# A change to a kernel

A Trainium2 kernel in raw Bass. Each change is traced through the code before it is run; then its result is given, and at the end why.

## The inputs

The reference program's inputs, by name, type and shape:

~~~text
x: float32 [50000, 128]
src: int32 [12500]
dst: int32 [12500]
edge_attr_2: float32 [12500, 2]
L0_gnn_W1: float32 [256, 256]
L0_gnn_b1: float32 [256]
L0_gnn_W2: float32 [512, 256]
L0_gnn_b2: float32 [256]
L0_gnn_W3: float32 [512, 128]
L0_gnn_b3: float32 [128]
L1_gnn_Wl: float32 [3, 2, 128]
L1_gnn_bl: float32 [3, 128]
L1_gnn_W: float32 [3, 128, 128]
L1_gnn_b: float32 [3, 128]
~~~

## The kernel

This version passes the check below. Parts that the changes do not touch are left out, as marked.

~~~python
import concourse.bass as bass
from concourse import mybir
from contextlib import ExitStack
N = 50000
E = 12500
D = 128
H = 256
P = 128
DT, DR = 4, 128
DB = DT * DR
PAIRS = (N // DB + 1) // 2
TAIL_T, TAIL_R = 3, 112
ST, SR = 4, 112
SB = ST * SR
EP = -(-E // SB) * SB
BLOCKS = EP // SB
COLS = EP // SR
assert COLS == SR and BLOCKS % 2 == 0
assert (2 * PAIRS - 1) * DB + TAIL_T * TAIL_R == N
PAD_NODE = N + EP
TAB_ROWS = N + EP + 2
ZERO_ROW = EP
CHUNK = EP // 8
INIT_COLS = -(-TAB_ROWS // P)
EPS = 1e-5
SLOPE = 0.01
MAGIC = float(0x5F3759DF)
NEWTON = 3
RSQRT_LINKS = 2 + 3 * NEWTON
LN_LINKS = 3 + RSQRT_LINKS
L1, L2, L3, L4, L5, G1, G2, G3 = range(8)
PHASES = 8
HIDDEN = (L1, L2, L3, L4)
GIN = (G1, G2, G3)
PARTS = {"check": 1, "flag": 2, "sort": 3, "runs0": 4, "runs1": 5, "rows": 6, "columns": 7,
         "coefficients": 28}
CHUNKS = 8
SORT_CHUNK = 8 * SR
SORT_CHUNKS = EP // SORT_CHUNK
assert EP % SORT_CHUNK == 0
PLACE = 2.0 ** -14
assert EP < 1 / PLACE
def gnn_kernel(nc, x, x_turned, src, dst, attr_t, w1, b1, w2, b2, w3, b3, wl, bl, wg, bg, out):
    f32, bf16, i32 = mybir.dt.float32, mybir.dt.bfloat16, mybir.dt.int32
    ALU = mybir.AluOpType
    ACT = mybir.ActivationFunctionType
    ctx = ExitStack()
    with ctx:
        def sb(name, shape, dt=f32):
            return ctx.enter_context(nc.sbuf_tensor(name, shape, dt))
        def sem(name):
            return ctx.enter_context(nc.semaphore(name))
        def sems(name):
            return [sem(f"{name}{q}") for q in range(2)]
        def dram(name, shape, dt=f32):
            return nc.dram_tensor(name, shape, dt, kind="Internal").ap()
        def wait(eng, s, count):
            if not (isinstance(count, int) and count <= 0):
                eng.wait_ge(s, count)
# ... lines 60 to 68 left out
        state_x = dram("state_x", (BLOCKS, P, 2, SB))
        res_x = dram("res_x", (2, BLOCKS, P, SB))
        ident = sb("ident", [P, P])
        w1_s = sb("w1_s", [P, 2, H])
        w2_s = sb("w2_s", [P, 4, H])
        w3_s = sb("w3_s", [P, 4, D])
        wg_s = sb("wg_s", [P, 3, D])
        wl_s = sb("wl_s", [3, 3, D])
        b1_s = sb("b1_s", [P, 2])
        b2_s = sb("b2_s", [P, 2])
        b3_s = sb("b3_s", [P, 1])
        bg_s = sb("bg_s", [P, 3])
        ones = sb("ones", [1, CHUNK])
        zero_rows = sb("zero_rows", [P, H])
        keep = sb("keep", [P, EP], bf16)
        dst_chunk = sb("dst_chunk", [P, CHUNK + 1], i32)
        rank_row = sb("rank_row", [1, 2, CHUNK])
        init_i = sb("init_i", [P, 1], i32)
        init_f = sb("init_f", [P, 1])
        node_init = sb("node_init", [P, INIT_COLS, 2])
        rows_i = sb("rows_i", [SR, 3, COLS], i32)
        rows_f = sb("rows_f", [SR, 4, COLS])
        cols_f = sb("cols_f", [SR, 4, COLS])
        slot_i = sb("slot_i", [SR, COLS], i32)
        slot_f = sb("slot_f", [SR, COLS])
        tmp = sb("tmp", [SR, 4, COLS])
# ... lines 95 to 110 left out
        flag_row = sb("flag_row", [1, COLS])
        flag_f = sb("flag_f", [1, 1])
        flag_i = sb("flag_i", [1, 1], i32)
        rs_a = sb("rs_a", [P, COLS])
        rs_b = sb("rs_b", [P, COLS])
        x_t = [[sb(f"x_t{q}{v}", [P, DB]) for v in range(2)] for q in range(2)]
        h_t = [[sb(f"h_t{q}{v}", [P, 2, DB]) for v in range(2)] for q in range(2)]
        z_t = [sb(f"z_t{q}", [P, DB]) for q in range(2)]
        y_rows = [sb(f"y_rows{q}", [P, DT, D]) for q in range(2)]
        y_t = [sb(f"y_t{q}", [P, DB]) for q in range(2)]
        u_t = [sb(f"u_t{q}", [P, DB]) for q in range(2)]
        g_t = [[sb(f"g_t{q}{v}", [P, DB]) for v in range(2)] for q in range(2)]
        g_rows = [[sb(f"g_rows{g}{q}", [P, DT, D]) for q in range(2)] for g in range(2)]
        z2_t = [sb(f"z2_t{q}", [P, DB]) for q in range(2)]
        out_rows = [sb(f"out_rows{q}", [P, DT, D]) for q in range(2)]
        stats = sb("stats", [P, 2 * DT, 6])
        mean_var = sb("mean_var", [P, 2 * DT, 2])
        rstd = sb("rstd", [P, 2 * DT])
        ln_a = sb("ln_a", [P, 2 * DT])
        ln_b = sb("ln_b", [P, 2 * DT])
        got = [sb(f"got{q}", [SR, ST, H]) for q in range(2)]
        scaled = [sb(f"scaled{q}", [SR, ST, H]) for q in range(2)]
        state = [sb(f"state{q}", [P, 2, SB]) for q in range(2)]
        res = [sb(f"res{q}", [P, SB]) for q in range(2)]
        agg = [sb(f"agg{q}", [P, 2, SB]) for q in range(2)]
        new = [sb(f"new{q}", [P, 2, SB]) for q in range(2)]
        lin = [sb(f"lin{q}", [P, SB]) for q in range(2)]
        msg = [sb(f"msg{q}", [P, SB]) for q in range(2)]
        attr = [sb(f"attr{q}", [3, SB]) for q in range(2)]
        new_rows = [sb(f"new_rows{q}", [SR, ST, H]) for q in range(2)]
        mm = [[ctx.enter_context(nc.psum_tensor(f"mm{q}{i}", [P, 512], f32)) for i in range(2)]
              for q in range(2)]
        ga = [ctx.enter_context(nc.psum_tensor(f"ga{i}", [P, 512], f32)) for i in range(2)]
        tr = [ctx.enter_context(nc.psum_tensor(f"tr{i}", [P, 512], f32)) for i in range(2)]
        weights_in = sem("weights_in")
        scratch_in = sem("scratch_in")
        pads_set = sem("pads_set")
        pads_in = sem("pads_in")
        ident_zero, ident_set = sem("ident_zero"), sem("ident_set")
        chunk_in, keep_done = sem("chunk_in"), sem("keep_done")
        rank_done, rank_out = sem("rank_done"), [sem(f"rank_out{q}") for q in range(2)]
        init_set, init_out = sem("init_set"), sem("init_out")
        rows_in, rows_cast = sem("rows_in"), sem("rows_cast")
        cols_t, cols_done = sem("cols_t"), sem("cols_done")
        dve_link = sem("dve_link")
        slot_made, index_made = sem("slot_made"), sem("index_made")
        scattered, tab_got = sems("scattered"), sems("tab_got")
        staged, out_staged = sem("staged"), sem("out_staged")
        stats_set = sem("stats_set")
        tab_read = sem("tab_read")
        coef_made = sem("coef_made")
        pe_left, act_left, dve_left = sem("pe_left"), sem("act_left"), sem("dve_left")
        x_loaded = [sems(f"x_loaded{q}") for q in range(2)]
        violations_made, violations_summed, flag_made = sem("violations_made"), sem("violations_summed"), sem("flag_made")
        flag_summed = sem("flag_summed")
        pre_in, pre_out = sems("pre_in"), sems("pre_out")
        sort_cols_in, sort_chunk_in, sort_chunk_read = sem("sort_cols_in"), sem("sort_chunk_in"), sem("sort_chunk_read")
        sort_iota, sort_link, sort_differences, sort_counted = (
            sem("sort_iota"), sem("sort_link"), sem("sort_differences"), sem("sort_counted"))
        sort_placed, sort_staged, sort_scattered = sem("sort_placed"), sem("sort_staged"), sem("sort_scattered")
        sort_rows_in, sort_cast, sort_stored = sem("sort_rows_in"), sem("sort_cast"), sem("sort_stored")
        layer_mm, h_ready = sem("layer_mm"), sem("h_ready")
        y_mm, z_ready, z_turned, ln1_done = sem("y_mm"), sem("z_ready"), sem("z_turned"), sem("ln1_done")
        y_turned, y_t_ready = sem("y_turned"), sem("y_t_ready")
        g_mm, u_ready, g_ready = sem("g_mm"), sem("u_ready"), sem("g_ready")
        g_turned, g_rows_ready = sem("g_turned"), sem("g_rows_ready")
        z2_ready, z2_turned, ln2_done = sem("z2_ready"), sem("z2_turned"), sem("ln2_done")
        ln1_link, ln2_link, ln_slot_link = sem("ln1_link"), sem("ln2_link"), sem("ln_slot_link")
        y_stored, out_stored = sems("y_stored"), sems("out_stored")
        g_stored = [sems(f"g_stored{g}") for g in range(2)]
        got_in, own_in, attr_in = sems("got_in"), sems("own_in"), sems("attr_in")
        state_in, res_in = sems("state_in"), sems("res_in")
        scale_done, turned, copied, scanned = sem("scale_done"), sem("turned"), sem("copied"), sem("scanned")
        summed = sem("summed")
        mm_done, lin_done, new_half, new_ready = sem("mm_done"), sem("lin_done"), sem("new_half"), sem("new_ready")
        back_turned, rows_ready = sem("back_turned"), sem("rows_ready")
        state_out, res_out, rows_out, out_scattered = (
            sems("state_out"), sems("res_out"), sems("rows_out"), sems("out_scattered"))
        block = ctx.enter_context(nc.Block())
        PADS = 4 + 2 + EP // CHUNK + 2
        flat = lambda t: t[:, :, :].rearrange("p j f -> p (j f)")[:, 0:SORT_CHUNK]
        sort_dst, sort_place, sort_diff, sort_less = flat(got[0]), flat(got[1]), flat(scaled[0]), flat(scaled[1])
        sort_iota_i = flat(new_rows[0]).bitcast(i32)
        edge_cols = state[0][:SR, 0, :].rearrange("p (t w) -> p t w", w=4)
        edge_rows = state[1][:SR, 0, :].rearrange("t (p w) -> t p w", w=4)
        def if_unsorted(eng):
            eng.wait_ge(flag_made, 1)
            return eng.If(eng.value_load(flag_i[0:1, 0:1]) > 0)
        def dense_blocks(k):
            if isinstance(k, int) and k == PAIRS - 1:
                return [(0, DT, DR), (1, TAIL_T, TAIL_R)]
            return [(0, DT, DR), (1, DT, DR)]
        def dense_view(table, k, q, tiles, rows):
            if tiles == DT:
                whole = table[0:(2 * PAIRS - 1) * DB, :]
                return whole.rearrange("(b j p) f -> b p j f", p=DR, j=DT)[2 * k + q]
            return table[N - tiles * rows:N, :].rearrange("(j p) f -> p j f", p=rows)
        def dense_run(eng, first, n, body):
            steps = list(range(first, first + n))
            def alone():
                k = steps.pop(0)
                body(k, k % 2, k // 2)
# ... lines 213 to 221 left out
            while steps:
                alone()
        class Step:
            def __init__(self, i, par):
                self.i, self.par = i, par
            def block(self, lag):
                par, half = (self.par - lag) % 2, self.i + (self.par - lag) // 2
                b = 2 * half + par
                if isinstance(b, int) and not 0 <= b < BLOCKS:
                    return None
                return b, par, half
        def phase_run(eng, body, more=0):
            peeled = 2 if more else 1
            for s in range(-1, 2 * peeled):
                body(Step(s // 2, s % 2))
            with eng.Fori(peeled, BLOCKS // 2 - 1) as i:
                body(Step(i, 0))
                body(Step(i, 1))
            for s in range(BLOCKS - 2, BLOCKS + 2 + more):
                body(Step(s // 2, s % 2))
        def dma_count(per_block, phase, half):
            before = sum(per_block.get(p, 0) for p in range(phase)) * (BLOCKS // 2)
            return 16 * (before + per_block[phase] * (half + 1))
        GOT = {p: 4 for p in range(PHASES)} | {L1: 1}
        ONCE_L1_G1 = {L1: 1, G1: 1}
        STATE = {L2: 1, L3: 1, L4: 1, L5: 1, G2: 1, G3: 1}
        STATE_OUT = {L1: 1, L2: 1, L3: 1, L4: 1, G1: 1, G2: 1}
        RES = {L5: 1, G3: 1}
        ROWS_OUT = {p: 1 for p in range(G3)}
        GIN_ONCE = {G1: 1, G2: 1, G3: 1}
        def schedule(dense, phase, part):
            k = 0
            for what, upto in PARTS.items():
                dense(k, upto - k)
                k = upto
                part(what)
            dense(k, PAIRS + 1 - k)
            for p in range(PHASES):
                phase(p)
        class Turnstile:
            def __init__(self, eng, mine):
                self.eng, self.mine, self.n = eng, mine, 0
# ... lines 264 to 269 left out
        def _(sp):
# ... lines 271 to 281 left out
            ):
                with nc.allow_non_contiguous_dma(reason="a few hundred words of biases"):
                    sp.dma_start(tile, view).then_inc(weights_in, 16)
            row = lambda a: a.rearrange("(a n) -> a n", a=1)
            square = lambda a: a.rearrange("(t p) -> t p", p=SR)
# ... lines 287 to 308 left out
            def dst_rows():
                sp.dma_start(rows_i[:, 0, :], square(dst_x[1:1 + EP])).then_inc(rows_in, 16)
                sp.dma_start(rows_i[:, 1, :], square(dst_x[2:2 + EP])).then_inc(rows_in, 16)
            def put_ranks(c):
                sp.wait_ge(rank_done, c + 1)
                sp.dma_start(row(rank_x[c * CHUNK:(c + 1) * CHUNK]),
                             rank_row[:, c % 2, :]).then_inc(rank_out[c % 2], 16)
# ... lines 316 to 364 left out
            def dense(first, n):
                def body(k, v, half):
                    if isinstance(k, int) and k == 0:
                        load_x(0, 0)
                        load_x(1, 1)
                        return
                    if not isinstance(k, int) or k < PAIRS - 1:
                        load_x(k + 1, 1 - v)
                    p = k - 1
                    for q, tiles, rows in dense_blocks(p):
                        sp.wait_ge(ln1_done, 2 * p + q + 1)
                        sp.dma_start(dense_view(g_tab[0], p, q, tiles, rows),
                                     y_rows[q][:rows, :tiles, :]).then_inc(y_stored[q], 16)
                    for g in range(2):
                        for q, tiles, rows in dense_blocks(p):
                            sp.wait_ge(g_rows_ready, 4 * p + 2 * g + q + 1)
                            sp.dma_start(dense_view(g_tab[1 + g], p, q, tiles, rows),
                                         g_rows[g][q][:rows, :tiles, :]).then_inc(g_stored[g][q], 16)
                    for q, tiles, rows in dense_blocks(p):
                        sp.wait_ge(ln2_done, 2 * p + q + 1)
                        sp.dma_start(dense_view(out, p, q, tiles, rows),
                                     out_rows[q][:rows, :tiles, :]).then_inc(out_stored[q], 16)
                dense_run(sp, first, n, body)
            def phase(ph):
                n0 = ph * BLOCKS
                def rows_of(b, table, base, width):
                    whole = table[base:base + EP, :].rearrange("(b j p) f -> b p j f", j=ST, p=SR)
                    return whole[b]
                def body(s):
                    if at := s.block(-1):
                        b, q, half = at
                        n = n0 + b
                        if ph == G1 and isinstance(b, int) and b < 2:
                            for r in range(2):
                                sp.wait_ge(rows_out[r], dma_count(ROWS_OUT, L5, BLOCKS // 2 - 1))
                        if ph in GIN:
                            wait(sp, turned, n - 1)
                            sp.dma_start(attr[q][:, :], attr_x[:, :].rearrange(
                                "r (b c) -> b r c", c=SB)[b]).then_inc(attr_in[q], 16)
                        if ph == G1:
                            sp.dma_start(scaled[q][:, :, 0:D],
                                         rows_of(b, g_tab[0], N, D)).then_inc(own_in[q], 16)
                        if ph in STATE:
                            if isinstance(b, int) and b < 2:
                                prev = max(p for p in STATE_OUT if p < ph)
                                sp.wait_ge(state_out[q], dma_count(STATE_OUT, prev, BLOCKS // 2 - 1))
                            wait(sp, mm_done, n - 1)
                            parts = 1 if ph in GIN else 2
                            sp.dma_start(state[q][:, 0:parts, :],
                                         state_x[b, :, 0:parts, :]).then_inc(state_in[q], 16)
                        if ph in RES:
                            if isinstance(b, int) and b < 2:
                                sp.wait_ge(res_out[q], dma_count(ONCE_L1_G1, L1 if ph == L5 else G1,
                                                                 BLOCKS // 2 - 1))
                            wait(sp, new_ready, n - 1)
                            sp.dma_start(res[q][:, :], res_x[ph == G3, b]).then_inc(res_in[q], 16)
                    if at := s.block(1):
                        b, q, half = at
                        if ph in ONCE_L1_G1:
                            sp.wait_ge(copied, ((ph == G1) * BLOCKS) + b + 1)
                            sp.dma_start(res_x[ph == G1, b], res[q][:, :]).then_inc(res_out[q], 16)
                        if ph in STATE_OUT:
                            parts = 1 if ph in GIN else 2
                            sp.wait_ge(new_ready, n0 + b + 1)
                            sp.dma_start(state_x[b, :, 0:parts, :],
                                         new[q][:, 0:parts, :]).then_inc(state_out[q], 16)
                    if at := s.block(2):
                        b, q, half = at
                        if ph in ROWS_OUT:
                            sp.wait_ge(rows_ready, n0 + b + 1)
                            if ph in HIDDEN:
                                to = rows_of(b, h_tab[ph % 2], 0, H)
                                sp.dma_start(to, new_rows[q][:, :, :]).then_inc(rows_out[q], 16)
                            else:
                                to = rows_of(b, g_tab[ph - L5], N, D)
                                sp.dma_start(to, new_rows[q][:, :, 0:D]).then_inc(rows_out[q], 16)
                phase_run(sp, body)
            schedule(dense, phase, part)
            for q in range(2):
                sp.wait_ge(out_scattered[q], 16 * 4 * BLOCKS // 2)
                sp.wait_ge(out_stored[q], 16 * PAIRS)
        @block.gpsimd
        def _(pool):
# ... lines 448 to 463 left out
            def gather(to, table, index, done):
                pool.indirect_dma_start(out=to, out_offset=None, in_=table,
                                        in_offset=bass.IndirectOffsetOnAxis(ap=index, axis=0)
                                        ).then_inc(done, 16)
            def scatter(table, index, of, done):
                pool.indirect_dma_start(out=table, in_=of, in_offset=None,
                                        out_offset=bass.IndirectOffsetOnAxis(ap=index, axis=0)
                                        ).then_inc(done, 16)
            def settled(done, count):
                pool.wait_ge(done, count)
                if not isinstance(count, int):
                    pool.tensor_tensor(out=carrier[:, :], in0=carrier[:, :], in1=carrier[:, :], op=ALU.add)
# ... lines 476 to 514 left out
                    def read(q, b):
                        pool.tensor_copy(of_dst[:, bass.ds(ST * b, ST), :], tab_now[q][:, 0:ST, :])
                        return pool.tensor_copy(of_src[:, bass.ds(ST * b, ST), :], tab_now[q][:, ST:2 * ST, :])
# ... lines 518 to 555 left out
            def phase(ph):
# ... lines 557 to 577 left out
                if ph in GIN:
                    for q in range(2):
                        pool.wait_ge((y_stored, g_stored[0], g_stored[1])[ph - G1][q], 16 * PAIRS)
                if ph == G3:
                    for q in range(2):
                        pool.wait_ge(out_stored[q], 16 * PAIRS)
                def body(s):
                    if at := s.block(-1):
                        b, q, half = at
                        if ph in GIN:
                            wait(pool, turned, n0 + b - 1)
                            if ph == G1 and isinstance(b, int) and b < 2:
                                pool.wait_ge(scale_done, G1 * BLOCKS)
                        else:
                            wait(pool, scale_done, n0 + b - 1)
                        pool.tensor_copy(idx_now[q][:, 0:ST], index[:, bass.ds(ST * b, ST)]).then_inc(staged, 1)
                        settled(staged, 2 * BLOCKS + n0 + b + 1)
                        for j in range(ST):
                            gather(got[q][:, j, 0:width], table, idx_now[q][:, j:j + 1], got_in[q])
                    if ph == G3 and (at := s.block(3)):
                        b, q, half = at
                        pool.wait_ge(rows_ready, n0 + b + 1)
                        wait(pool, out_scattered[q], 16 * ST * half)
                        pool.tensor_copy(out_idx[q][:, :], scatter_idx[:, bass.ds(ST * b, ST)]).then_inc(out_staged, 1)
                        pool.wait_ge(out_stored[q], 16 * PAIRS)
                        settled(out_staged, b + 1)
                        for j in range(ST):
                            scatter(out, out_idx[q][:, j:j + 1], new_rows[q][:, j, 0:D], out_scattered[q])
# ... lines 606 to 608 left out
        def _(pe):
            leave = Turnstile(pe, pe_left)
            pe.wait_ge(ident_set, 1)
            pe.wait_ge(weights_in, 160)
            def part(what):
                k = PARTS.get(what) - 1
# ... lines 615 to 632 left out
            def turn_back(to, of, tiles, rows):
                for j in range(tiles):
                    last = pe.transpose(to[:rows, j * D:(j + 1) * D], of[:, j * rows:(j + 1) * rows], ident[:, :])
                return last
            def product(to, weights, moving, cols):
                for i, (w, m) in enumerate(zip(weights, moving)):
                    last = pe.matmul(to[:, 0:cols], w, m, start=i == 0, stop=i == len(weights) - 1)
                return last
            def dense(first, n):
                def body(k, v, half):
# ... lines 643 to 670 left out
                    def gin(g):
                        for q, tiles, rows in prev:
# ... lines 673 to 676 left out
                            else:
                                pe.wait_ge(g_ready, 6 * p + 2 * (g - 1) + q + 1)
                                moving = g_t[q][(g - 1) % 2][:, 0:c]
                            product(ga[q], [wg_s[:, g, :]], [moving], c).then_inc(g_mm, 1)
                    def gin_rows(g):
                        for q, tiles, rows in prev:
# ... lines 683 to 700 left out
                    for q, tiles, rows in mine:
                        pe.wait_ge(z_ready, 2 * k + q + 1)
                        wait(pe, u_ready, 6 * k - 1 + q)
                        turn_back(ga[q], z_t[q], tiles, rows).then_inc(z_turned, 1)
                dense_run(pe, first, n, body)
            def phase(ph):
                n0 = ph * BLOCKS
                def body(s):
                    if at := s.block(0):
                        b, q, half = at
                        n = n0 + b
                        wait(pe, scanned, n)
                        if ph in GIN:
                            pe.wait_ge(attr_in[q], dma_count(GIN_ONCE, ph, half))
                            pe.wait_ge(got_in[q], dma_count(GOT, ph, half))
                            if ph == G1:
                                pe.wait_ge(own_in[q], 16 * (half + 1))
                                wait(pe, copied, BLOCKS + b)
                                turn(ga[1], scaled[q][:, :, 0:D], ST, SR)
                            pe.matmul(ga[0][:, 0:SB], wl_s[:, ph - G1, :], attr[q][:, :], start=True, stop=False)
                            for j in range(ST):
                                last = pe.matmul(ga[0][:, j * SR:(j + 1) * SR], got[q][:, j, 0:D],
                                                 ident[:SR, :SR], start=False, stop=j == ST - 1)
                        else:
                            pe.wait_ge(scale_done, n + 1)
                            if ph == L1:
                                wait(pe, copied, b)
                            for i in range(2):
                                last = turn(ga[i], scaled[q][:, :, i * D:(i + 1) * D], ST, SR)
                        last.then_inc(turned, 1)
                    if at := s.block(1):
                        b, q, half = at
                        n = n0 + b
                        wait(pe, new_ready, n - 1)
                        if ph in GIN:
                            pe.wait_ge(summed, n - G1 * BLOCKS + 1)
                            last = product(mm[q][0], [wg_s[:, ph - G1, :]], [agg[q][:, 1, :]], SB)
                        else:
                            pe.wait_ge(scanned, n + 1)
                            if ph == L1:
                                pe.wait_ge(copied, b + 1)
                                moving, w, k = [res[q][:, :], agg[q][:, 0, :]], w1_s, 2
                            else:
                                pe.wait_ge(state_in[q], dma_count(STATE, ph, half))
                                moving = [state[q][:, 0, :], state[q][:, 1, :], agg[q][:, 0, :], agg[q][:, 1, :]]
                                w, k = (w3_s if ph == L5 else w2_s), 4
                            for i in range(1 if ph == L5 else 2):
                                last = product(mm[q][i], [w[:, r, i * P:(i + 1) * P] for r in range(k)], moving, SB)
                        last.then_inc(mm_done, 1)
                    if at := s.block(2):
                        b, q, half = at
                        n = n0 + b
                        pe.wait_ge(new_ready, n + 1)
                        wait(pe, rows_ready, n)
                        if ph in HIDDEN:
                            turn_back(tr[0], new[q][:, 0, :], ST, SR)
                            last = turn_back(tr[1], new[q][:, 1, :], ST, SR)
                        else:
                            last = turn_back(tr[0], new[q][:, ph == G3, :], ST, SR)
                        last.then_inc(back_turned, 1)
# ... lines 761 to 764 left out
        def _(act):
            leave = Turnstile(act, act_left)
            act.wait_ge(weights_in, 160)
            def part(what):
                if what == "flag":
# ... lines 770 to 772 left out
                    act.wait_ge(flag_summed, 1)
                    act.activation(flag_i[:, :], flag_f[:, :], ACT.Copy).then_inc(flag_made, 1)
                if what == "columns":
                    act.wait_ge(cols_t, 1)
                    act.activation(cols_f[:, :, :].rearrange("p a b -> p (a b)"), mm[0][1][:SR, 0:4 * COLS],
                                   ACT.Copy).then_inc(cols_done, 1)
            def dense(first, n):
                def body(k, v, half):
                    run = not isinstance(k, int) or k < PAIRS
                    fol = not isinstance(k, int) or k > 0
                    mine = dense_blocks(k) if run else []
                    p = k - 1
                    prev = dense_blocks(p) if fol else []
                    def tanh(l, only=(0, 1)):
                        for q, tiles, rows in mine:
                            if q not in only:
                                continue
                            c = tiles * rows
                            act.wait_ge(layer_mm, 8 * k + 2 * l + q + 1)
                            for i in range(2):
                                last = act.activation(h_t[q][l % 2][:, i, 0:c], mm[q][i][:, 0:c], ACT.Tanh,
                                                      bias=(b2_s if l else b1_s)[:, i:i + 1])
                            last.then_inc(h_ready, 1)
                    def linear(g):
                        for q, tiles, rows in prev:
                            c = tiles * rows
                            act.wait_ge(g_mm, 6 * p + 2 * g + q + 1)
                            act.activation(u_t[q][:, 0:c], ga[q][:, 0:c], ACT.Identity,
                                           bias=bg_s[:, g:g + 1]).then_inc(u_ready, 1)
                    def rows_copy(g):
                        for q, tiles, rows in prev:
                            act.wait_ge(g_turned, 4 * p + 2 * g + q + 1)
                            wait(act, g_stored[g][q], 16 * p)
                            act.activation(g_rows[g][q][:rows, :tiles, :].rearrange("p j f -> p (j f)"),
                                           tr[q][:rows, 0:tiles * D], ACT.Copy).then_inc(g_rows_ready, 1)
                    tanh(0)
                    tanh(1, (0,))
                    for q, tiles, rows in prev:
                        act.wait_ge(y_turned, 2 * p + q + 1)
                        act.activation(y_t[q][:, 0:tiles * rows], ga[q][:, 0:tiles * rows],
                                       ACT.Copy).then_inc(y_t_ready, 1)
                    tanh(1, (1,))
                    linear(0)
                    tanh(2)
                    linear(1)
                    rows_copy(0)
                    tanh(3)
                    linear(2)
                    rows_copy(1)
                dense_run(act, first, n, body)
            def phase(ph):
                n0 = ph * BLOCKS
                def body(s):
                    if ph in (L1, G1) and (at := s.block(0)):
                        b, q, half = at
                        act.wait_ge(turned, n0 + b + 1)
                        wait(act, res_out[q], dma_count(ONCE_L1_G1, ph, half - 1))
                        wait(act, mm_done, n0 + b - 1)
                        if ph == G1:
                            wait(act, summed, b - 1)
                        act.activation(res[q][:, :], ga[1][:, 0:SB], ACT.Copy).then_inc(copied, 1)
                    if ph not in GIN and (at := s.block(-1)):
                        b, q, half = at
                        n = n0 + b
                        act.wait_ge(got_in[q], dma_count(GOT, ph, half))
                        wait(act, turned, n - 1)
                        for j in range(ST):
                            w = D if ph == L1 else H
                            last = act.activation(scaled[q][:, j, 0:w], got[q][:, j, 0:w], ACT.Copy,
                                                  scale=coef[:, bass.ds(ST * b + j, 1)])
                        if ph == L1:
                            last = act.activation(scaled[q][:, :, D:2 * D], got[q][:, :, D:2 * D], ACT.Copy)
                        last.then_inc(scale_done, 1)
                    if ph in GIN and (at := s.block(0)):
                        b, q, half = at
                        act.wait_ge(turned, n0 + b + 1)
                        wait(act, scanned, n0 + b - 1)
                        act.activation(msg[q][:, :], ga[0][:, 0:SB], ACT.Relu).then_inc(scale_done, 1)
                    if at := s.block(1):
                        b, q, half = at
                        n = n0 + b
                        if ph in HIDDEN:
                            act.wait_ge(mm_done, n + 1)
                            wait(act, back_turned, n - 1)
                            if not (ph == L1 and isinstance(b, int) and b < 2):
                                count = (dma_count(STATE_OUT, ph, half - 1))
                                act.wait_ge(state_out[q], count)
                            for i in range(2):
                                last = act.activation(new[q][:, i, :], mm[q][i][:, 0:SB], ACT.Tanh,
                                                      bias=(b1_s if ph == L1 else b2_s)[:, i:i + 1])
                            last.then_inc(new_ready, 1)
                        elif ph in GIN:
                            act.wait_ge(mm_done, n + 1)
                            wait(act, new_ready, n - 1)
                            act.activation(lin[q][:, :], mm[q][0][:, 0:SB], ACT.Identity,
                                           bias=bg_s[:, ph - G1:ph - G1 + 1]).then_inc(lin_done, 1)
# ... lines 869 to 874 left out
        def _(dve):
# ... lines 876 to 888 left out
            def layer_norm(blocks, link_sem, index, done_sem, arrived, free):
                count = [index * LN_LINKS]
                def done(instruction):
                    count[0] = count[0] + 1
                    instruction.then_inc(link_sem, 1)
                    dve.wait_ge(link_sem, count[0])
                for q, tiles, rows, bank, to in blocks:
                    arrived(q)
                    for j in range(tiles):
                        last = dve.bn_stats(stats[:rows, q * DT + j, :], bank[:rows, j * D:(j + 1) * D])
                done(last)
                dve.memset(ln_b[:, :], 0.0)
                for q, tiles, rows, bank, to in blocks:
                    for j in range(tiles):
                        last = dve.bn_aggr(mean_var[:rows, q * DT + j, :], stats[:rows, q * DT + j, :])
                done(last)
                w = max(q * DT + tiles for q, tiles, *_ in blocks)
                r = max(rows for _, _, rows, *_ in blocks)
                done(dve.tensor_scalar(rs_a[:r, 0:w], mean_var[:r, 0:w, 1], EPS, None, ALU.add))
                rsqrt(rstd[:r, 0:w], rs_a[:r, 0:w], ln_a[:r, 0:w], ln_b[:r, 0:w], done)
                for q, tiles, rows, bank, to in blocks:
                    free(q)
                    for j in range(tiles):
                        c = q * DT + j
                        last = dve.tensor_scalar(to[:rows, j, 0:D], bank[:rows, j * D:(j + 1) * D],
                                                 mean_var[:rows, c, 0:1], rstd[:rows, c:c + 1],
                                                 ALU.subtract, ALU.mult)
                    last.then_inc(done_sem, 1)
            for t in agg:
                dve.memset(t[:, :, :], 0.0)
            dve.memset(stats[:, :, :], 1.0)
            dve.memset(mean_var[:, :, :], 1.0).then_inc(stats_set, 1)
            dve.memset(column_of_ones[:, :], 1.0)
            def runs(c):
                dve.wait_ge(chunk_in, 16 * (c + 1))
                at = slice(c * CHUNK, (c + 1) * CHUNK)
                dve.tensor_tensor(out=keep[:, at], in0=dst_chunk[:, 1:CHUNK + 1], in1=dst_chunk[:, 0:CHUNK],
                                  op=ALU.is_equal).then_inc(keep_done, 1)
                dve.wait_ge(keep_done, c + 1)
                if c >= 2:
                    dve.wait_ge(rank_out[c % 2], 16 * (c // 2))
                if c:
                    dve.wait_ge(rank_done, c)
                before = rank_row[:, (c - 1) % 2, CHUNK - 1:CHUNK] if c else 0.0
                dve.tensor_tensor_scan(rank_row[:, c % 2, :], keep[0:1, at], ones[:, :], before,
                                       ALU.mult, ALU.add).then_inc(rank_done, 1)
            def sort():
# ... lines 936 to 951 left out
                for c in range(SORT_CHUNKS):
                    dve.wait_ge(sort_chunk_in, 16 * (c + 1))
                    dve.tensor_copy(sort_dst, dst_chunk[:SR, 0:SORT_CHUNK]).then_inc(sort_chunk_read, 1)
                    link(dve.tensor_scalar(bound, own_place, -PLACE * SORT_CHUNK * c, None, ALU.add))
                    dve.wait_ge(sort_chunk_read, c + 1)
# ... lines 957 to 1026 left out
            def dense(first, n):
                def body(k, v, half):
                    run = not isinstance(k, int) or k < PAIRS
                    fol = not isinstance(k, int) or k > 0
                    mine = dense_blocks(k) if run else []
                    p = k - 1
                    prev = dense_blocks(p) if fol else []
                    for g in range(3):
                        for q, tiles, rows in prev:
                            c = tiles * rows
                            dve.wait_ge(u_ready, 6 * p + 2 * g + q + 1)
                            dve.scalar_tensor_tensor(out=g_t[q][g % 2][:, 0:c], in0=u_t[q][:, 0:c], scalar=SLOPE,
                                                     in1=u_t[q][:, 0:c], op0=ALU.mult, op1=ALU.max).then_inc(g_ready, 1)
                            if g == 2:
                                dve.wait_ge(g_ready, 6 * p + 2 * g + q + 1)
                                dve.tensor_tensor(out=z2_t[q][:, 0:c], in0=g_t[q][0][:, 0:c], in1=y_t[q][:, 0:c],
                                                  op=ALU.add).then_inc(z2_ready, 1)
                    for q, tiles, rows in mine:
                        c = tiles * rows
                        dve.wait_ge(y_mm, 2 * k + q + 1)
                        dve.scalar_tensor_tensor(out=z_t[q][:, 0:c], in0=mm[q][0][:, 0:c], scalar=b3_s[:, 0:1],
                                                 in1=x_t[q][v][:, 0:c], op0=ALU.add, op1=ALU.add).then_inc(z_ready, 1)
                    if mine:
                        layer_norm([(q, t, r, ga[q], y_rows[q]) for q, t, r in mine], ln1_link, k, ln1_done,
                                   lambda q: dve.wait_ge(z_turned, 2 * k + q + 1),
                                   lambda q: wait(dve, y_stored[q], 16 * k))
                    if prev:
                        layer_norm([(q, t, r, tr[q], out_rows[q]) for q, t, r in prev], ln2_link, p, ln2_done,
                                   lambda q: dve.wait_ge(z2_turned, 2 * p + q + 1),
                                   lambda q: wait(dve, out_stored[q], 16 * p))
                dense_run(dve, first, n, body)
            def phase(ph):
                n0 = ph * BLOCKS
                def body(s):
                    if at := s.block(0):
                        b, q, half = at
                        n = n0 + b
                        if ph in GIN:
                            dve.wait_ge(scale_done, n + 1)
                        else:
                            dve.wait_ge(turned, n + 1)
                        wait(dve, mm_done, n - 1)
                        wait(dve, scanned, n)
                        for i in range(2 if L1 < ph <= L5 else 1):
                            last = dve.tensor_tensor_scan(
                                agg[q][:, i, :], keep[:, bass.ds(SB * b, SB)],
                                msg[q][:, :] if ph in GIN else ga[i][:, 0:SB],
                                agg[1 - q][:, i, SB - 1:SB], ALU.mult, ALU.add)
                        last.then_inc(scanned, 1)
                        if ph in GIN:
                            dve.wait_ge(scanned, n + 1)
                            if ph == G1:
                                dve.wait_ge(copied, BLOCKS + b + 1)
                            else:
                                dve.wait_ge(state_in[q], dma_count(STATE, ph, half))
                            own = res[q][:, :] if ph == G1 else state[q][:, 0, :]
                            dve.tensor_tensor(out=agg[q][:, 1, :], in0=agg[q][:, 0, :], in1=own,
                                              op=ALU.add).then_inc(summed, 1)
                    if at := s.block(1):
                        b, q, half = at
                        n = n0 + b
                        if ph == L5:
                            dve.wait_ge(mm_done, n + 1)
                            dve.wait_ge(res_in[q], dma_count(RES, ph, half))
                            wait(dve, back_turned, n - 1)
                            if isinstance(b, int) and b < 2:
                                dve.wait_ge(state_out[q], dma_count(STATE_OUT, L4, BLOCKS // 2 - 1))
                            dve.scalar_tensor_tensor(out=new[q][:, 0, :], in0=mm[q][0][:, 0:SB], scalar=b3_s[:, 0:1],
                                                     in1=res[q][:, :], op0=ALU.add, op1=ALU.add).then_inc(new_ready, 1)
                        elif ph in GIN:
                            dve.wait_ge(lin_done, n - G1 * BLOCKS + 1)
# ... lines 1098 to 1112 left out
                            last.then_inc(new_ready, 1)
                    if at := s.block(2):
                        b, q, half = at
                        n = n0 + b
                        def free(_):
                            if ph == G3:
                                if isinstance(b, int) and b < 2:
                                    dve.wait_ge(rows_out[q], dma_count(ROWS_OUT, G2, BLOCKS // 2 - 1))
                                else:
                                    dve.wait_ge(out_scattered[q], 16 * ST * half)
                            else:
                                wait(dve, rows_out[q], dma_count(ROWS_OUT, ph, half - 1))
                        if ph in (L5, G3):
                            layer_norm([(0, ST, SR, tr[0], new_rows[q])], ln_slot_link,
                                       b + (ph == G3) * BLOCKS, rows_ready,
                                       lambda _: dve.wait_ge(back_turned, n + 1), free)
                        else:
                            dve.wait_ge(back_turned, n + 1)
                            free(q)
                            for i in range(2 if ph in HIDDEN else 1):
                                last = dve.tensor_copy(
                                    new_rows[q][:, :, i * D:(i + 1) * D],
                                    tr[i][:SR, 0:ST * D].rearrange("p (j f) -> p j f", f=D))
                            last.then_inc(rows_ready, 1)
                leave()
                phase_run(dve, body)
            schedule(dense, phase, part)
def kernel(x, src, dst, edge_attr_2, L0_gnn_W1, L0_gnn_b1, L0_gnn_W2, L0_gnn_b2, L0_gnn_W3, L0_gnn_b3,
           L1_gnn_Wl, L1_gnn_bl, L1_gnn_W, L1_gnn_b):
    import numpy as np
    import concourse.bacc as bacc
    from concourse import mybir as mb
    from concourse.bass_utils import run_bass_kernel_spmd
    nc = bacc.Bacc("TRN2", target_bir_lowering=False, num_devices=1)
    given = {
        "x": x, "x_turned": np.asarray(x).T, "src": src, "dst": dst, "attr_t": np.asarray(edge_attr_2).T,
        "w1": L0_gnn_W1, "b1": L0_gnn_b1, "w2": L0_gnn_W2, "b2": L0_gnn_b2, "w3": L0_gnn_W3, "b3": L0_gnn_b3,
        "wl": L1_gnn_Wl, "bl": L1_gnn_bl, "wg": L1_gnn_W, "bg": L1_gnn_b,
    }
    arrays, args = {}, []
    for name, a in given.items():
        a = np.ascontiguousarray(a)
        arrays[f"in_{name}"] = a
        args.append(nc.dram_tensor(f"in_{name}", a.shape, mb.dt.from_np(a.dtype), kind="ExternalInput").ap())
    args.append(nc.dram_tensor("out_x", (TAB_ROWS, D), mb.dt.float32, kind="ExternalOutput").ap())
    gnn_kernel(nc, *args)
    r = run_bass_kernel_spmd(nc, [arrays], core_ids=[0])
    return r.results[0]["out_x"][:N]
~~~

## The check

Each version is built for the chip and then run in the instruction-level simulator with its race detector on. The run must end, and the outputs must be finite and agree with the reference within bounds. A version can fail by a data race, a semaphore race, a deadlock, NaN or inf, wrong values, a read of memory that it has not written, or a refusal by the build. The simulator fills memory that was never written with NaN and refuses most reads of bytes that still belong to an earlier tile. The race detector takes semaphore waits and drains, with what follows from them, as order. Queue order serves between TensorE's matmuls and transposes, except in the row-tile case below; on another engine it does not order a compute instruction's write after an earlier compute instruction's read, whatever the distance. It also counts as data races, when nothing orders them, two engines on one PSUM bank and 32-partition quadrant, reads included; two matmuls from different row tiles of one tiling mode into one bank and quadrant; and two Pool instructions in which different Q7 cores both read or both write the same 16 partitions, the cores being counted from each operand's start partition. A wait on an engine's compute instruction covers its earlier compute instructions. Most reads of SBUF or PSUM bytes last written under another tensor's name are refused, padding included.

## Change 1, to the kernel above

~~~diff
--- before.py
+++ after.py
@@ -32,6 +32,7 @@
 PHASES = 8
 HIDDEN = (L1, L2, L3, L4)
 GIN = (G1, G2, G3)
+SPLIT = (L2, L3, L4)
 PARTS = {"check": 1, "flag": 2, "sort": 3, "runs0": 4, "runs1": 5, "rows": 6, "columns": 7,
          "coefficients": 28}
 CHUNKS = 8
@@ -41,7 +42,7 @@
 PLACE = 2.0 ** -14
 assert EP < 1 / PLACE
 def gnn_kernel(nc, x, x_turned, src, dst, attr_t, w1, b1, w2, b2, w3, b3, wl, bl, wg, bg, out):
-    f32, bf16, i32 = mybir.dt.float32, mybir.dt.bfloat16, mybir.dt.int32
+    f32, f32r, bf16, i32 = mybir.dt.float32, mybir.dt.float32r, mybir.dt.bfloat16, mybir.dt.int32
     ALU = mybir.AluOpType
     ACT = mybir.ActivationFunctionType
     ctx = ExitStack()
@@ -79,6 +80,8 @@
         b3_s = sb("b3_s", [P, 1])
         bg_s = sb("bg_s", [P, 3])
         ones = sb("ones", [1, CHUNK])
+        w2_hi = sb("w2_hi", [P, 4, H], f32r)
+        w2_lo = sb("w2_lo", [P, 4, H], f32r)
         zero_rows = sb("zero_rows", [P, H])
         keep = sb("keep", [P, EP], bf16)
         dst_chunk = sb("dst_chunk", [P, CHUNK + 1], i32)
@@ -120,7 +123,8 @@
         y_t = [sb(f"y_t{q}", [P, DB]) for q in range(2)]
         u_t = [sb(f"u_t{q}", [P, DB]) for q in range(2)]
         g_t = [[sb(f"g_t{q}{v}", [P, DB]) for v in range(2)] for q in range(2)]
-        g_rows = [[sb(f"g_rows{g}{q}", [P, DT, D]) for q in range(2)] for g in range(2)]
+        g_rows_pair = [sb(f"g_rows_pair{q}", [P, 2 * DT, D]) for q in range(2)]
+        g_rows = [[g_rows_pair[q][:, g * DT:(g + 1) * DT, :] for q in range(2)] for g in range(2)]
         z2_t = [sb(f"z2_t{q}", [P, DB]) for q in range(2)]
         out_rows = [sb(f"out_rows{q}", [P, DT, D]) for q in range(2)]
         stats = sb("stats", [P, 2 * DT, 6])
@@ -131,13 +135,16 @@
         got = [sb(f"got{q}", [SR, ST, H]) for q in range(2)]
         scaled = [sb(f"scaled{q}", [SR, ST, H]) for q in range(2)]
         state = [sb(f"state{q}", [P, 2, SB]) for q in range(2)]
-        res = [sb(f"res{q}", [P, SB]) for q in range(2)]
-        agg = [sb(f"agg{q}", [P, 2, SB]) for q in range(2)]
-        new = [sb(f"new{q}", [P, 2, SB]) for q in range(2)]
-        lin = [sb(f"lin{q}", [P, SB]) for q in range(2)]
-        msg = [sb(f"msg{q}", [P, SB]) for q in range(2)]
+        res = [u_t[q][:, 0:SB] for q in range(2)]
+        agg = [h_t[q][0][:, :, 0:SB] for q in range(2)]
+        new = [h_t[q][1][:, :, 0:SB] for q in range(2)]
+        state_hi, state_lo, agg_hi, agg_lo = (
+            [sb(f"{name}{q}", [P, 2, SB], f32r) for q in range(2)]
+            for name in ("state_hi", "state_lo", "agg_hi", "agg_lo"))
+        lin = [z_t[q][:, 0:SB] for q in range(2)]
+        msg = [y_t[q][:, 0:SB] for q in range(2)]
         attr = [sb(f"attr{q}", [3, SB]) for q in range(2)]
-        new_rows = [sb(f"new_rows{q}", [SR, ST, H]) for q in range(2)]
+        new_rows = [g_rows_pair[q][:SR, :, :].rearrange("p (j a) f -> p j (a f)", a=2) for q in range(2)]
         mm = [[ctx.enter_context(nc.psum_tensor(f"mm{q}{i}", [P, 512], f32)) for i in range(2)]
               for q in range(2)]
         ga = [ctx.enter_context(nc.psum_tensor(f"ga{i}", [P, 512], f32)) for i in range(2)]
@@ -182,6 +189,9 @@
         state_in, res_in = sems("state_in"), sems("res_in")
         scale_done, turned, copied, scanned = sem("scale_done"), sem("turned"), sem("copied"), sem("scanned")
         summed = sem("summed")
+        agg_zero = sem("agg_zero")
+        w2_high_made, w2_split = sem("w2_high_made"), sem("w2_split")
+        state_high, agg_high, low_made = sem("state_high"), sem("agg_high"), sem("low_made")
         mm_done, lin_done, new_half, new_ready = sem("mm_done"), sem("lin_done"), sem("new_half"), sem("new_ready")
         back_turned, rows_ready = sem("back_turned"), sem("rows_ready")
         state_out, res_out, rows_out, out_scattered = (
@@ -190,7 +200,7 @@
         PADS = 4 + 2 + EP // CHUNK + 2
         flat = lambda t: t[:, :, :].rearrange("p j f -> p (j f)")[:, 0:SORT_CHUNK]
         sort_dst, sort_place, sort_diff, sort_less = flat(got[0]), flat(got[1]), flat(scaled[0]), flat(scaled[1])
-        sort_iota_i = flat(new_rows[0]).bitcast(i32)
+        sort_iota_i = keep[:SR, 0:2 * SORT_CHUNK].bitcast(i32)
         edge_cols = state[0][:SR, 0, :].rearrange("p (t w) -> p t w", w=4)
         edge_rows = state[1][:SR, 0, :].rearrange("t (p w) -> t p w", w=4)
         def if_unsorted(eng):
@@ -735,6 +745,17 @@
                         if ph in GIN:
                             pe.wait_ge(summed, n - G1 * BLOCKS + 1)
                             last = product(mm[q][0], [wg_s[:, ph - G1, :]], [agg[q][:, 1, :]], SB)
+                        elif ph in SPLIT:
+                            pe.wait_ge(w2_split, 1)
+                            pe.wait_ge(low_made, 2 * (n - L2 * BLOCKS + 1))
+                            for i in range(2):
+                                weights, moving = [], []
+                                for high, low, at in ((state_hi[q], state_lo[q], 0), (agg_hi[q], agg_lo[q], 2)):
+                                    for r in range(2):
+                                        w_high, w_low = (w[:, at + r, i * P:(i + 1) * P] for w in (w2_hi, w2_lo))
+                                        weights += [w_high, w_low, w_high]
+                                        moving += [high[:, r, :], high[:, r, :], low[:, r, :]]
+                                last = product(mm[q][i], weights, moving, SB)
                         else:
                             pe.wait_ge(scanned, n + 1)
                             if ph == L1:
@@ -831,6 +852,14 @@
                         if ph == G1:
                             wait(act, summed, b - 1)
                         act.activation(res[q][:, :], ga[1][:, 0:SB], ACT.Copy).then_inc(copied, 1)
+                    if ph in SPLIT and (at := s.block(0)):
+                        b, q, half = at
+                        n = n0 + b
+                        act.wait_ge(state_in[q], dma_count(STATE, ph, half))
+                        wait(act, mm_done, n - 1)
+                        act.activation(state_hi[q][:, :, :], state[q][:, :, :], ACT.Copy).then_inc(state_high, 1)
+                        act.wait_ge(scanned, n + 1)
+                        act.activation(agg_hi[q][:, :, :], agg[q][:, :, :], ACT.Copy).then_inc(agg_high, 1)
                     if ph not in GIN and (at := s.block(-1)):
                         b, q, half = at
                         n = n0 + b
@@ -914,11 +943,14 @@
                                                  mean_var[:rows, c, 0:1], rstd[:rows, c:c + 1],
                                                  ALU.subtract, ALU.mult)
                     last.then_inc(done_sem, 1)
-            for t in agg:
-                dve.memset(t[:, :, :], 0.0)
             dve.memset(stats[:, :, :], 1.0)
             dve.memset(mean_var[:, :, :], 1.0).then_inc(stats_set, 1)
             dve.memset(column_of_ones[:, :], 1.0)
+            dve.wait_ge(weights_in, 160)
+            dve.tensor_copy(w2_hi[:, :, :], w2_s[:, :, :]).then_inc(w2_high_made, 1)
+            dve.wait_ge(w2_high_made, 1)
+            dve.tensor_tensor(out=w2_lo[:, :, :], in0=w2_s[:, :, :], in1=w2_hi[:, :, :].bitcast(f32),
+                              op=ALU.subtract).then_inc(w2_split, 1)
             def runs(c):
                 dve.wait_ge(chunk_in, 16 * (c + 1))
                 at = slice(c * CHUNK, (c + 1) * CHUNK)
@@ -1073,6 +1105,15 @@
                                 msg[q][:, :] if ph in GIN else ga[i][:, 0:SB],
                                 agg[1 - q][:, i, SB - 1:SB], ALU.mult, ALU.add)
                         last.then_inc(scanned, 1)
+                        if ph in SPLIT:
+                            m = n - L2 * BLOCKS
+                            dve.wait_ge(state_high, m + 1)
+                            dve.tensor_tensor(out=state_lo[q][:, :, :], in0=state[q][:, :, :], in1=state_hi[q][:, :, :].bitcast(f32),
+                                              op=ALU.subtract).then_inc(low_made, 1)
+                            dve.wait_ge(agg_high, m + 1)
+                            dve.tensor_tensor(out=agg_lo[q][:, :, :], in0=agg[q][:, :, :],
+                                              in1=agg_hi[q][:, :, :].bitcast(f32), op=ALU.subtract
+                                              ).then_inc(low_made, 1)
                         if ph in GIN:
                             dve.wait_ge(scanned, n + 1)
                             if ph == G1:
@@ -1122,6 +1163,9 @@
                                     dve.wait_ge(out_scattered[q], 16 * ST * half)
                             else:
                                 wait(dve, rows_out[q], dma_count(ROWS_OUT, ph, half - 1))
+                                if ph == L1 and isinstance(b, int) and b < 2:
+                                    for g in range(2):
+                                        dve.wait_ge(g_stored[g][q], 16 * PAIRS)
                         if ph in (L5, G3):
                             layer_norm([(0, ST, SR, tr[0], new_rows[q])], ln_slot_link,
                                        b + (ph == G3) * BLOCKS, rows_ready,
@@ -1135,6 +1179,11 @@
                                     tr[i][:SR, 0:ST * D].rearrange("p (j f) -> p j f", f=D))
                             last.then_inc(rows_ready, 1)
                 leave()
+                if ph == L1:
+                    for t in agg:
+                        last = dve.memset(t[:, :, :], 0.0)
+                    last.then_inc(agg_zero, 1)
+                    dve.wait_ge(agg_zero, 1)
                 phase_run(dve, body)
             schedule(dense, phase, part)
 def kernel(x, src, dst, edge_attr_2, L0_gnn_W1, L0_gnn_b1, L0_gnn_W2, L0_gnn_b2, L0_gnn_W3, L0_gnn_b3,
~~~

### Trace

1. The hunks, in order.
- `SPLIT = (L2, L3, L4)` and the dtype `f32r` are added.
- `w2_hi` and `w2_lo` are added, [128,4,256] float32r each.
- `g_rows` becomes two halves of a new `g_rows_pair{q}`, [128,8,128].
- `res` becomes a view of `u_t`, `agg` of `h_t[q][0]`, `new` of `h_t[q][1]`, `lin` of `z_t`, `msg` of `y_t`. `new_rows[q]` becomes a view of `g_rows_pair[q]`. The buffers `state_hi`, `state_lo`, `agg_hi` and `agg_lo` are new.
- Semaphores `agg_zero`, `w2_high_made`, `w2_split`, `state_high`, `agg_high`, `low_made` are added.
- `sort_iota_i` moves to bytes of `keep`.
- PE gets a split product of 12 matmuls per bank. ACT gets two rounding copies. DVE gets the w2 split, two subtractions per block, and a wait on `g_stored` in `free`. The `agg` memset moves behind `leave()` of L1.

2. Shapes and legality. `keep[:SR, 0:1792]` in bf16, bitcast to int32, is [112,896], and SORT_CHUNK is 896. `new_rows` regroups eight rows of 128 into [112,4,256]: j=0 covers rows 0 and 1, adjacent in memory. `agg[q]` is [128,2,448] inside [128,2,512]. Each product has two float32r operands and a 448-column fp32 output, inside one 2 KiB bank. The subtractions read SBUF and all start at partition 0. Nothing illegal is seen here. Net SBUF growth is 36864 − 33280 = 3584 bytes per partition. Allocations are left out, so no total can be formed.

3. Weight split. DVE waits `weights_in` 160, writes `w2_hi` with `w2_high_made`, waits 1, and writes `w2_lo` with `w2_split`. PE waits `w2_split` 1 before reading either. The wait on the later DVE instruction covers the earlier one. This closes.

4. Are state and agg halves written before PE reads them? At L2 block 0, n=28 and m=0. ACT waits `state_in`, copies `state_hi` (`state_high`=1), waits `scanned` 29, and copies `agg_hi` (`agg_high`=1). DVE waits 1 on each and raises `low_made` to 2. PE waits `low_made` 2*(28-28+1)=2. The dropped PE waits on `scanned` and `state_in` follow through this chain. A middle block, n=40, gives m=12, `low_made` 26. The last, n=111, gives 168, and 84 blocks times 2 is 168.

5. Are the halves released before they are overwritten? For block n, ACT waits `mm_done` n-1, which means block n-2 of the same q has been multiplied. DVE carries the same wait before its scan. PE's `mm_done` for n-2 also followed DVE's reads of `agg_hi` and `state_hi`, through `low_made`. SP reloads `state[q]` after `mm_done` n-1, so the new ACT and DVE reads of `state` are covered too. Closed by `wait(act, mm_done, n - 1)` and its DVE twin.

6. Can the new waits form a cycle? At step s, DVE needs ACT's copies of block s. ACT needs `scanned` for that block, and the scan is issued before DVE waits for `agg_high`. The scan needs `turned`, which needs `scale_done`, issued by ACT one step earlier. PE at step s multiplies block s-1, whose low halves DVE made at step s-1. No cycle appears.

7. `agg` zeros. The memsets come after `leave()` in L1, then `dve.wait_ge(agg_zero, 1)` precedes the first scan. The first scan reads column 447 of `agg[1]`, a zero. Component 1 stays zero until the L2 scans. The old dense readers and writers of `h_t` are on PE and ACT. The Turnstile body is left out, so its handover is not claimed. The same omission covers `new` over `h_t` and `res` over `u_t`.

8. `sort_iota_i` in `keep`. `runs` writes `keep` after the `sort` part in the DVE schedule. The iota and most of the sort are left out, so the exact waits are not claimed. The tensor name is the same for both uses.

9. `new_rows[q]` now occupies bytes that the last dense stores read. SP issues, for p=48, `dense_view(g_tab[1 + g], ...)` from `g_rows[g][q]` with `.then_inc(g_stored[g][q], 16)`, bringing each to 16*49=784. ACT's `wait(act, g_stored[g][q], 16 * p)` at p=48 demands only 768. It protects the copy into the buffer and leaves the final store outstanding. The new line meant for this store is `dve.wait_ge(g_stored[g][q], 16 * PAIRS)`, under `ph == L1 and isinstance(b, int) and b < 2`.

10. Is that branch ever taken? DVE calls `phase_run(dve, body)`, so `more` is 0 and `peeled` is 1. The peeled steps are s = -1, 0, 1. With lag 2 they give b = -3, -2, -1, and `block` returns None. Then comes `eng.Fori(1, 13)`. `Step(i, 0).block(2)` has par 0 and half i-1, so b = 2*(i-1), and its first value is 0. `Step(i, 1).block(2)` first gives 1. Both are expressions of the loop register, not Python ints. The last peeled steps 26 to 29 give b = 24 to 27. So b in {0, 1} is never an int at lag 2, and no `g_stored` wait is emitted.

11. Does something else order the first write of `new_rows[0]`? In the first loop trip DVE waits `back_turned` 1 and `rows_out[0]` with dma_count(ROWS_OUT, L1, half-1) = 16*half = 0, which holds at once. `back_turned` 1 comes from PE after `new_ready` 1, from ACT after `mm_done` 1, from PE after `scanned` 1 and `copied` 1, then `turned`, `scale_done` and `got_in`. The ACT waits on `state_out` are skipped or zero for these blocks, and those on `res_out` are zero. None waits for an SP store. `got_in` comes from Pool, whose printed waits on `g_stored` are under `ph in GIN`. Pool's phase opening is partly left out (lines 557 to 577), so a wait there cannot be excluded.

12. Does SP queue order help? SP issued the `g_tab` stores before the phase, but issue is not completion. The Trainium skill's DMA page states that completion is not FIFO per issuing engine and that the completion semaphore is the available order. SP itself waits on no `g_stored`. `leave()` counts engines, and the DMA's own read would still need its semaphore. DVE's `tensor_copy` writes partitions 0 to 111 of `g_rows_pair0`, columns of all eight rows, while the p=48, q=0 DMAs read those bytes. Nothing printed orders the pair.

13. Remaining aliases. `lin` over `z_t` and `msg` over `y_t` have no dense DMA reader. `res` over `u_t` has DVE readers in dense. `g_rows` halves in dense are disjoint between g=0 and g=1.

14. Weighing. The split arithmetic and its semaphores hold. The fault found is the integer-guarded wait that is never emitted, leaving a write after a DMA read without order in SBUF. It is met at the first block of L1, before any value could go wrong. Only an unseen Pool wait could close it. The forecast is a data race on `g_rows_pair`.

Verdict before the run: it fails with a data race (chance of passing: 14 in 100).

### Result

The version failed with a data race.

~~~text
RaceCondition: Single-core race (core 0)
WRITE(g_rows_pair0) without proper synchronization with prior op READ(g_rows_pair0) that updates g_stored00 to 784, but this WRITE only waited on g_stored00 >= 768. The prior op is SDMA packets on HWDGE queue of SP (qSPDynamicHW) engines 0,1,2,3,4,5,6,7,8,9,10,11,12,13,14,15 (#536 on engine 0).
Prior Instruction I-646 :  SP DMACopy wait:S[g_rows_ready]>=193 out=[dt.float32@g_tab1_set+6291456:[[128, 128], [16384, 4], [1, 128]]] in=[dt.float32@g_rows_pair0_set:[[1024, 128], [128, 4], [1, 128]]] queue=qSPDynamicHW mode=Copy oob_is_err=True cce_op=AluOpType.bypass single_packet=False ant_dge_precooked=True  update:S[g_stored00]+=16
Current Instruction I-12068 : DVE TensorCopy wait:S[rows_out0]>=R[DVE_tmp_12065] out=[dt.float32@g_rows_pair0_set:[[1024, 112], [256, 4], [1, 128]]] in=[dt.float32@tr0_set:[[512, 112], [1, 512]]] 
~~~

## Trying a fix

Step 10 of the trace found this. I-12068 is the DVE `tensor_copy` into `new_rows[0]`, and I-646 the last SP store from the g=0 half of `g_rows_pair0`. That store brings `g_stored00` to 784, while only 768, ACT's 16*48, had been waited for. The DVE needs 784 before `phase_run`, for both halves and parities.

~~~diff
--- before.py
+++ after.py
@@ -1164,7 +1164,4 @@
                             else:
                                 wait(dve, rows_out[q], dma_count(ROWS_OUT, ph, half - 1))
-                                if ph == L1 and isinstance(b, int) and b < 2:
-                                    for g in range(2):
-                                        dve.wait_ge(g_stored[g][q], 16 * PAIRS)
                         if ph in (L5, G3):
                             layer_norm([(0, ST, SR, tr[0], new_rows[q])], ln_slot_link,
@@ -1185,4 +1182,7 @@
                     last.then_inc(agg_zero, 1)
                     dve.wait_ge(agg_zero, 1)
+                    for g in range(2):
+                        for q in range(2):
+                            dve.wait_ge(g_stored[g][q], 16 * PAIRS)
                 phase_run(dve, body)
             schedule(dense, phase, part)
~~~

Four waits for 784 now stand in straight-line DVE code before every L1 write of `new_rows`, so all stores from both buffers have finished reading. SP issues those stores in its dense part, and they depend on no L1 work by the DVE, so no cycle is seen. No space is added. The remaining risk is a second race over the `h_t`, `u_t` or `keep` views, whose handover rests partly on left-out lines, or a numerical bound missed by the split product. Chance of passing: 77 in 100.

The patched version passed the check.

The run confirms that the four waits for 784 close the reported race and that nothing else fails the check; the patched version was not run on a chip. The patch cures the fault and keeps all of change 1 but the guarded wait in `free`. The waits stand before DVE's first L1 scan, though only the `new_rows` write needs them, so the scans are ordered after those stores too. An unguarded `g_stored` wait for L1 in `free` is another place.

## Why change 1 failed

The rule that decides the case comes from the Trainium skill's DMA page: completion is not FIFO per issuing engine, and the full completion semaphore is the order available. An engine's write over bytes that a DMA reads therefore has to be ordered after that read. A wait for the DMA's full count does this, whether the writing engine makes it or another engine whose work the write follows. So does a wait for the full count of a later DMA that uses every ring of the first, since within one ring a later packet's write comes after an earlier packet's read.

In the kernel before change 1, `new_rows` and `g_rows` were separate tensors, so the dense stores needed no such wait from DVE.

On a chip nothing orders the pair either, so `g_tab[1]` could receive overwritten rows. How often is not run.

The trace in hindsight. Steps 9 and 10 decided it: 784 against 768, and b in {0, 1} never an int at lag 2. The message shows both numbers and a wait against a register.

Step 14 is false in "Only an unseen Pool wait could close it": the Turnstile lines are left out too, as step 7 says, so they could have held a wait as well. Step 12's "`leave()` counts engines" is a guess at those lines, and its "SP itself waits on no `g_stored`" holds only for the printed lines of SP. Step 12 is also wrong that one `tensor_copy` writes columns of all eight rows: I-12068, with `[256, 4]` and `[1, 128]`, writes rows 0, 2, 4 and 6, and the copy for i=1 writes the other four.

The first result settles that no unseen Pool or Turnstile wait covers the pair in the message. The doubt of step 7 (handover of `h_t` and `u_t`) rested on left-out lines; the patched version, which keeps those aliases, settles it for the checker. The message does not name q=1; the patched version waits on both semaphores of that parity too.

To carry over. When a change aliases a buffer onto one that an earlier phase's DMA still reads, and guards the new wait with `isinstance(b, int)`, work out from the peeling count and the lag whether those blocks are ever Python ints, and compare the emitted wait with the last store's count.
